# A change to a kernel

A Trainium2 kernel in raw Bass. Each change is traced through the code before it is run; then its result is given, and at the end why.

## The inputs

From the reference program:

~~~python
kernel_name = 'mk_xattn_seq_d4_seqx_r4_67b0c2'
~~~

The reference program's inputs, by name, type and shape:

~~~text
x: float32 [32, 128, 1024]
ctx_4096: float32 [32, 128, 1024]
mask_Bx1x4096_ff1: float32 [32, 1, 1024]
L0_xattn_W_in: float32 [384, 128]
L0_xattn_b_in: float32 [384]
L0_xattn_W_out: float32 [128, 128]
L0_xattn_b_out: float32 [128]
L1_xattn_W_in: float32 [384, 128]
L1_xattn_b_in: float32 [384]
L1_xattn_W_out: float32 [128, 128]
L1_xattn_b_out: float32 [128]
L2_xattn_W1: float32 [6, 6]
L2_xattn_g1: float32 [6]
L2_xattn_b1: float32 [6]
L2_xattn_W2: float32 [3, 6]
L2_xattn_g2: float32 [3]
L2_xattn_b2: float32 [3]
L2_xattn_W3: float32 [1, 3]
L2_xattn_g3: float32 [1]
L2_xattn_b3: float32 [1]
L3_xattn_W_in: float32 [384, 128]
L3_xattn_b_in: float32 [384]
L3_xattn_W_out: float32 [128, 128]
L3_xattn_b_out: float32 [128]
~~~

## The kernel

This version passes the check below. Parts that the changes do not touch are left out, as marked.

~~~python
from contextlib import ExitStack
import numpy as np
import concourse.bass as bass
from concourse import mybir
F32 = mybir.dt.float32
BF16 = mybir.dt.bfloat16
U16 = mybir.dt.uint16
ALU = mybir.AluOpType
ACT = mybir.ActivationFunctionType
AX = mybir.AxisListType
N, C, T = 32, 128, 1024
H, DH, CHUNK = 8, 16, 64
NT = T // 128
K, KP = 30, 32
ROUNDS = KP // 8
EPS = 1e-5
# ... lines 17 to 19 left out
LAYERS = 3
KEY_BUFS = 3
BPB = 2
BODY = N // BPB
BPD = 2
BODY_D = N // BPD
PAIRS = T // (2 * CHUNK)
BSTEPS = LAYERS * PAIRS
STEPS = BPB * BSTEPS
PASSES = BPB * LAYERS
TILES = BPB * NT
SPAN = STEPS // TILES
HALF = T // 2
# ... lines 33 to 42 left out
HOT_AT, FETCH_AT, SELECT_AT = 8, 10, 12
APART_AT, R2_AT, YX_AT, ABS_AT, RATIO_AT, ANGLE_AT, TURN_AT, SPH_AT = 34, 36, 39, 41, 42, 44, 46, 47
TAIL = SPH_AT + 1
GROUPS = 32
NF = NT * GROUPS
HALF_G = GROUPS // 2 * 24
TOP_PARTS = ("M0 m2 I0 i2", "R0 r2 M1 m3", "I1 i3 R1")
DIST_BUFS = 4
def real(i, r, per):
    return not isinstance(i, int) or 0 <= i * per + r < BODY * per
# ... lines 53 to 59 left out
        part = s % PAIRS - 2
# ... lines 61 to 82 left out
    at = (1 if not isinstance(i, int) else i) * (BPB if name == "xx" else PASSES) + rel
# ... lines 84 to 101 left out
def attention_and_neighbours(nc, dram, keep):
    with ExitStack() as es:
        def sb(name, shape, dt=F32):
            return es.enter_context(nc.sbuf_tensor(name, shape, dt))
        def ps(name, shape, dt=F32):
            return es.enter_context(nc.psum_tensor(name, shape, dt))
        counts = []
        def sem(name):
            counts.append(es.enter_context(nc.semaphore(name)))
            return counts[-1]
# ... lines 112 to 164 left out
        own = sb("own", [128, 3, NT, GROUPS])
# ... lines 166 to 176 left out
        hot, ay, ax, flag, sph = low_all, r2, r2m, r2, angle
# ... lines 178 to 181 left out
        SC = ps("SC", [128, 2, 512])
# ... lines 183 to 379 left out
            def squares(i, ub, h):
                bank = claim(i, ("xx", ub, h))
                landed(pe, ctx_in, i, ub)
                pe.wait_ge(squared, START + i * BPB + ub + 1)
                if h < 2:
                    pe.matmul(bank, half_neg[:, :], sq[:, h * HALF:(h + 1) * HALF], start=True, stop=True).then_inc(pj_ready, 1)
                    return
                for t in range(NT):
                    pe.matmul(bank[:, 8 + 3 * t:11 + 3 * t], ctx[:, ub % BPB, t * 128:(t + 1) * 128], perm3[:, :], start=True, stop=True)
                for t in range(NT):
                    last = pe.matmul(bank[:, t:t + 1], sq[:, t * 128:(t + 1) * 128], half_neg[:, 0:1], start=True, stop=True)
                last.then_inc(pj_ready, 1)
# ... lines 392 to 490 left out
        def _(act):
# ... lines 492 to 502 left out
            def squares(i, ub, h):
                bank, free = produced(i, ("xx", ub, h))
                if h < 2:
                    act.wait_ge(dist_row_ready, START + i * BPB + ub)
                    act.activation(vrow[:, h * HALF:(h + 1) * HALF], bank, ACT.Identity).then_inc(free, 1)
                    return
                act.activation(xcol[:, ub % BPB, :], bank[:, 0:32], ACT.Identity, scale=2.0).then_inc(free, 1)
                copied(act, i, ("xx", ub, 2))
                act.wait_ge(table_ready, at_least(i, START + i * BPB + ub - 1, START))
                act.activation(pts[:, ub % BPB, :], xcol[:, ub % BPB, 8:32], ACT.Identity, scale=0.5).then_inc(col_ready, 1)
# ... lines 513 to 528 left out
            def step(i, s):
# ... lines 530 to 537 left out
                if real(i, s, STEPS) and s % SPAN < 2:
# ... lines 539 to 541 left out
                    act.activation(dist[:, tt % DIST_BUFS, h * HALF:(h + 1) * HALF], PD[:, :], ACT.Identity, scale=2.0,
                                   bias=xcol[:, u, tt % NT:tt % NT + 1]).then_inc(pd_copied, 1)
                if real(i, s, STEPS):
# ... lines 545 to 547 left out
                    for g in range(8):
                        last = act.activation(prob[:, s % 4, g * CHUNK:(g + 1) * CHUNK], SC[:, s % 2, g * CHUNK:(g + 1) * CHUNK], ACT.Exp,
                                              bias=row_max[:, s % 2, g:g + 1], accum_out=row_sum[:, s % 2, g:g + 1])
# ... lines 551 to 557 left out
                if real(i, r, STEPS):
# ... lines 559 to 561 left out
                    act.activation(o_t[:, (r // 4) % 2, (r % 4) * 128:(r % 4 + 1) * 128], OP[:, r % 2, :], ACT.Identity,
                                   bias=b_in[:, (r // PAIRS) % LAYERS, 2:3]).then_inc(o_ready, 1)
# ... lines 564 to 568 left out
                for e in range(2):
                    at = lagging_tile(i, s, FETCH_AT + e)
# ... lines 571 to 616 left out
        def _(pool):
# ... lines 618 to 621 left out
            def split_row(i, ub, part, prior):
                row = dist_row[:, ub % BPB, :]
# ... lines 624 to 642 left out
                if part == SPLITS:
                    pool.tensor_copy(row[64:96, :], rest[64:96, :]).then_inc(dist_row_ready, 1)
# ... lines 645 to 647 left out
                pool.wait_ge(pool_split, START + (i * BPB + ub) * SPLITS + part + 1)
            def masked_keys(i, q):
                qw, qp = q // PAIRS, q % PAIRS
                if qp == 0:
                    copied(pool, i, ("k", qw, 0))
                    copied(pool, i, ("k", qw, 1))
                pool.wait_ge(scored, at_least(i, START + i * STEPS + q - KEY_BUFS + 1, START))
                for ch in range(2):
                    t0 = (2 * qp + ch) * CHUNK
                    kk = k_t[:, qw % 2, t0:t0 + CHUNK].unsqueeze(1).to_broadcast([128, 8, CHUNK])
                    hm = head_mask[:, :].unsqueeze(2).to_broadcast([128, 8, CHUNK])
                    last = pool.tensor_tensor(k_bd[:, q % KEY_BUFS, ch, :].rearrange("p (h k) -> p h k", h=8), kk, hm, ALU.mult)
# ... lines 660 to 665 stand in the diff
                    pr = prob[:, r % 4, :].rearrange("p (h k) -> p h k", h=8)
                    pool.tensor_tensor(pr, pr, row_rec[:, r % 2, :].unsqueeze(2).to_broadcast([128, 8, CHUNK]), ALU.mult).then_inc(normed, 1)
# ... lines 668 to 675 stand in the diff
                    h = (r % PAIRS) // 4
                    copied(pool, i, ("y", r // PAIRS, h))
                    half = slice(h * HALF, (h + 1) * HALF)
                    if jj == 0:
                        landed(pool, x_in, i, uu)
                    else:
                        pool.wait_ge(applied[0], START + i * BPB + uu + 1)
                    pool.tensor_tensor(y_b[:, y_half(r // PAIRS), half], y_b[:, y_half(r // PAIRS), half], xb[:, uu % BPB, half], ALU.add).then_inc(added, 1)
                r = s - LAG_BN
                if real(i, r, STEPS) and r % PAIRS == PAIRS - 1 and place(r)[0] < 2:
                    jj, uu = place(r)
                    norm = i * 2 * BPB + 2 * uu + jj
                    pool.wait_ge(moments_ready, START + norm + 1)
                    pool.wait_ge(applied[jj], START + i * BPB + uu)
                    alone(pool)
                    pool.tensor_scalar(rstd[:, jj, 0:1], moments[:, jj, 1:2], 1.0, EPS, ALU.mult, ALU.add).then_inc(pool_ln, 1)
                    pool.wait_ge(pool_ln, START + norm * 2 + 1)
                    pool.tensor_tensor(rstd[:, jj, 1:2], rstd[:, jj, 0:1], pow_half[:, :], ALU.pow).then_inc(pool_ln, 1)
                    pool.wait_ge(pool_ln, START + norm * 2 + 2)
# ... lines 695 to 699 left out
                at = lagging_tile(i, s, SELECT_AT)
# ... lines 701 to 703 left out
            def make_table(i, v):
# ... lines 705 to 715 left out
                src, dst = pts[:, v % BPB, :], table[:, v % BPB, :, :]
# ... lines 717 to 720 left out
                pool.tensor_copy(dst[:, 2, :], left[:, 1, :]).then_inc(table_ready, 1)
            def select(i, v, t):
# ... lines 723 to 730 left out
                mine = oh_b[:, t * GROUPS:(t + 1) * GROUPS, :].unsqueeze(3).to_broadcast([128, GROUPS, 8, 3])
# ... lines 732 to 802 left out
        def _(dve):
# ... lines 804 to 853 left out
            def step(i, s):
# ... lines 855 to 867 left out
                if real(i, r, STEPS) and r % 4 == 3:
# ... lines 869 to 879 left out
                    half = slice(h * HALF, (h + 1) * HALF)
# ... lines 881 to 887 left out
                if real(i, r, STEPS) and r % PAIRS == PAIRS - 1 and place(r)[0] < 2:
                    jj, uu = place(r)
                    norm = i * 2 * BPB + 2 * uu + jj
# ... lines 891 to 895 left out
                    dve.bn_aggr(moments[:, jj, :], stats[:, :, :]).then_inc(moments_ready, 1)
# ... lines 897 to 903 left out
                if v is not None:
# ... lines 905 to 907 left out
                    wide = [128, NF, 4, 2]
                    dve.tensor_tensor(oh_b[:, :, :].rearrange("p n (m two) -> p n m two", two=2), high[:, :, :].unsqueeze(2).to_broadcast(wide),
                                      iota8[:, :].rearrange("p (m two) -> p m two", two=2).unsqueeze(1).to_broadcast(wide), ALU.is_equal).then_inc(high_ready, 1)
                at = lagging_tile(i, s, HOT_AT)
# ... lines 912 to 936 left out
            def indices(i, v):
                b = i * BPB + v
                n = 0
                def link(ins):
                    nonlocal n
                    n += 1
                    ins.then_inc(low_step, 1)
                    dve.wait_ge(low_step, START + b * 2 + n)
                    alone(dve)
                here = nbr[:, v % BPB, :, :].rearrange("p t k -> p (t k)")
                dve.tensor_scalar(low_u[:, :], here, 127, None, ALU.bitwise_and)
                link(dve.transpose(nbr_t[:, :], here))
                dve.wait_ge(low_out, START + b * 64)
                dve.tensor_copy(low[:, :, :].rearrange("p t k -> p (t k)"), low_u[:, :]).then_inc(low_ready, 1)
                link(dve.tensor_scalar(high_u[:, :], nbr_t[:, :], 7, None, ALU.logical_shift_right))
# ... lines 952 to 970 stand in the diff
        def ps(name, shape, dt=F32):
# ... lines 972 to 1089 stand in the diff
            def link(ins):
                nonlocal n
# ... lines 1092 to 1199 stand in the diff
    with ExitStack() as es:
        def sb(name, shape, dt=F32):
            return es.enter_context(nc.sbuf_tensor(name, shape, dt))
        def ps(name, shape, dt=F32):
            return es.enter_context(nc.psum_tensor(name, shape, dt))
        counts = []
        def sem(name):
            counts.append(es.enter_context(nc.semaphore(name)))
            return counts[-1]
        ident = sb("d_ident", [128, 128])
        iota = sb("iota_a", [128, 128], BF16)
        minus_half = sb("d_minus_half", [128, 1])
        nb = sb("nb", [128, NT * KP], U16)
        nb_t = sb("nb_t", [128, NT * KP], U16)
        lo_u = sb("lo_u", [128, NT * KP], U16)
        hi_u = sb("hi_u", [128, NT * KP], U16)
        lo2 = sb("lo2", [128, BPD, NT, GROUPS, 2], BF16)
        hi2 = sb("hi2", [128, 2, QG, 2], BF16)
        iota_m = sb("iota_m", [128, 8], BF16)
        at_n = sb("at_n", [128, NT * KP])
        at_t = sb("at_t", [128, NT * KP])
        rest = sb("d_rest", [128, 2, NT * KP])
        at3 = sb("at3", [128, 3, 2, QG, 2], BF16)
        oh_a = sb("d_oh_a", [128, 2, GROUPS, 128], BF16)
# ... lines 1224 to 1233 stand in the diff
        DM = ps("DM", [128, DM_BANKS, 512])
        XT = ps("XT", [128, 2, 512])
        AG = ps("AG", [128, 2, 512])
        consts_in = sem("d_consts_in")
        x2_in = [sem(f"x2_in{u}") for u in range(BPD)]
        y3_in = [sem(f"y3_in{u}") for u in range(BPD)]
# ... lines 1240 to 1259 left out
        out_done = [sem(f"out_done{u}") for u in range(BPD)]
# ... lines 1261 to 1280 left out
        def _(sp):
            for dst, name in CONSTS:
                sp.dma_start(dst, dram[name]).then_inc(consts_in, 16)
            for u in range(BPD):
                sp.wait_ge(out_done[u], START)
                sp.dma_start(x2[:, u, :], dram["x2"][u]).then_inc(x2_in[u], 16)
                sp.dma_start(y3[:, u, :], dram["y3"][u]).then_inc(y3_in[u], 16)
# ... lines 1288 to 1298 left out
            def body(i, u):
                b = counter(i, u)
                spread_blocks(i, u, 1)
                if not is_first(i, u):
                    before, slot = counter(i, u - 1), (u - 1) % BPD
# ... lines 1304 to 1325 left out
        def _(pe):
# ... lines 1327 to 1446 left out
        def _(dve):
            dve.wait_ge(consts_in, START + 16 * len(CONSTS))
            def indices(b, u):
                n = 0
                def link(ins):
                    nonlocal n
                    n += 1
                    ins.then_inc(dstep, 1)
                    dve.wait_ge(dstep, START + b(D_STEPS, n))
# ... lines 1456 to 1459 left out
                wide = [128, NT * KP, 2]
# ... lines 1461 to 1463 left out
            def weights(b):
# ... lines 1465 to 1467 left out
            def spread(b, i, u, t):
                if t >= 2 or not is_first(i, u):
                    dve.wait_ge(dense_ready, START + b(2 * NT, 2 * (t - 1)))
                wide = [128, GROUPS, 64, 2]
# ... lines 1472 to 1474 left out
            def one_hot_blocks(b):
                wide = [128, 2 * QG, 4, 2]
                dve.tensor_tensor(oh_m[:, :, :, :].rearrange("p h c (m two) -> p (h c) m two", two=2),
                                  hi2[:, :, :, :].rearrange("p h c two -> p (h c) two").unsqueeze(2).to_broadcast(wide),
                                  iota_m[:, :].rearrange("p (m two) -> p m two", two=2).unsqueeze(1).to_broadcast(wide), ALU.is_equal).then_inc(oh_m_ready, 1)
            def compact_blocks(b, i, u, h):
# ... lines 1481 to 1484 left out
                wide = [128, QG, 4, 2]
# ... lines 1486 to 1490 left out
            def read_sum(b, u, hh):
                dve.wait_ge(summed, START + b(2, hh + 1))
                half = slice(hh * HALF, (hh + 1) * HALF)
                dve.tensor_tensor(y[:, u, half], AG[:, hh, :], y3[:, u, half], ALU.add).then_inc(read_out, 1)
            def first_half(i, u):
                b, j = counter(i, u), i if u >= 0 else i - 1
                dve.wait_ge(xy_ready, START + b(1, 1))
                dve.wait_ge(out_done[u % BPD], START + j * 16)
                read_sum(b, u % BPD, 0)
            def moments_of(b, u):
# ... lines 1501 to 1503 left out
                dve.bn_stats(stats[:, 1, :], y[:, u, HALF:T]).then_inc(dve_stats, 1)
# ... lines 1505 to 1507 left out
                dve.bn_aggr(moments[:, :], stats[:, :, :]).then_inc(moments_ready, 1)
# ... lines 1509 to 1526 left out
            weights(counter(0, 0))
            one_hot_blocks(counter(0, 0))
            for h in range(2):
                compact_blocks(counter(0, 0), 0, 0, h)
            all_batches(dve, body)
            first_half(BODY_D - 1, BPD - 1)
            moments_of(counter(BODY_D - 1, BPD - 1), BPD - 1)
D_STEPS = 4
def build(nc, dram):
# ... lines 1536 to 1542 stand in the diff
    return (np.asarray(a, np.float32).view(np.uint32) >> 16).astype(np.uint16)
def widened(bits):
    return (np.asarray(bits).astype(np.uint32) << 16).view(np.float32)
def constants():
    out = {"ident": np.eye(128, dtype=np.float32)}
    hm = np.zeros((C, H), np.float32)
    hm[np.arange(C), np.arange(C) // DH] = DH ** -0.5
    out["head_mask"] = hm
    pick = np.zeros((96, 128), np.float32)
    pick[[0, 32, 64]] = 1.0
    out["pick3"] = high_bits(pick)
    out["ones3"] = high_bits(np.ones((3, 128)))
    left, parts = np.float32(-1e9), []
    for _ in range(3):
        parts.append(widened(high_bits(left)))
        left = left - parts[-1]
    assert left == 0
    out["neg3"] = np.array(parts, np.float32).reshape(3, 1)
    out["half_neg"] = np.full((128, 128), -0.5, np.float32)
    out["pow_half"] = np.full((128, 1), -0.5, np.float32)
    out["perm3"] = np.eye(128, dtype=np.float32)[:, [0, 2, 1]]
# ... lines 1564 to 1572 stand in the diff
_LAYER_NAMES = ["L0_xattn", "L1_xattn", "L3_xattn"]
def kernel(**inputs):
    import concourse.bacc as _bacc
    from concourse.bass_utils import run_bass_kernel_spmd as _run
    nc = _bacc.Bacc("TRN2", target_bir_lowering=False, num_devices=1)
    arrays, dram = {}, {}
    def given(name, a):
        a = np.ascontiguousarray(a)
        arrays[f"in_{name}"] = a
        return nc.dram_tensor(f"in_{name}", a.shape, mybir.dt.from_np(a.dtype), kind="ExternalInput").ap()
# ... lines 1583 to 1590 left out
        dram[name] = given(name, np.asarray(inputs[f"L2_xattn_{name}"]).reshape(1, -1))
    for name, a in constants().items():
        dram[name] = given(name, a)
        if a.dtype == np.uint16:
            dram[name] = dram[name].bitcast(BF16)
    dram["low"] = nc.dram_tensor("low_scratch", (N, NT, GROUPS * 128), BF16, kind="Internal").ap()
    dram["sph"] = [nc.dram_tensor(f"sph_scratch{c}", (N, 128, NF), F32, kind="Internal").ap() for c in range(3)]
    dram["x2"] = nc.dram_tensor("x2_scratch", (N, C, T), F32, kind="Internal").ap()
    dram["y3"] = nc.dram_tensor("y3_scratch", (N, C, T), F32, kind="Internal").ap()
    dram["out"] = nc.dram_tensor("out", (N, C, T), F32, kind="ExternalOutput").ap()
# ... lines 1601 to 1603 left out
~~~

## The check

Each version is built for the chip and then run in the instruction-level simulator with its race detector on. The run must end, and the outputs must be finite and agree with the reference within bounds. A version can fail by a data race, a semaphore race, a deadlock, NaN or inf, wrong values, a read of memory that it has not written, or a refusal by the build. The simulator fills memory that was never written with NaN and refuses most reads of bytes that still belong to an earlier tile.

## Change 1, to the kernel above

~~~diff
--- before.py
+++ after.py
@@ -660,6 +660,8 @@
                 last.then_inc(kbd_ready, 1)
             def step(i, s):
                 u = s // BSTEPS
+                if real(i, s + KEY_BUFS - 1, STEPS) and real(i, s, STEPS):
+                    masked_keys(i, s + KEY_BUFS - 1)
                 r = s - LAG_SUM
                 if real(i, r, STEPS):
                     pool.wait_ge(recip_ready, START + i * STEPS + r + 1)
@@ -668,8 +670,6 @@
                 part = s % BSTEPS - SPLIT_AT
                 if real(i, s, STEPS) and 0 <= part <= SPLITS and real(i, u + 1, BPB):
                     split_row(i, u + 1, part, START + i * STEPS + r + 1)
-                if real(i, s + KEY_BUFS - 1, STEPS) and real(i, s, STEPS):
-                    masked_keys(i, s + KEY_BUFS - 1)
                 r = s - LAG_Y
                 if real(i, r, STEPS) and r % 4 == 3 and place(r)[0] < 2:
                     jj, uu = place(r)
@@ -952,19 +952,14 @@
                 dve.tensor_copy(high[:, :, :], high_u[:, :].unsqueeze(2).to_broadcast([128, NF, 2])).then_inc(high_pair, 1)
             mask_rows(0, 0)
             all_steps(dve, step)
-M_ALL = float(N * T * K)
-COLS = N * NF
-LOADS = 4
-PIECES = 8
-PIECE = COLS // PIECES
 SLOPE = 0.2
-SERIAL = ["sum1", "all1", "centred", "squares1", "sum_sq1", "all_sq1", "var1", "pow1", "u1",
-          "sum2", "all2", "mean2", "squares2", "sum_sq2", "all_sq2", "var2", "pow2", "shift2",
-          "sum3", "all3", "mean3", "squares3", "sum_sq3", "all_sq3", "var3", "pow3", "shift3",
-          "logit", "less_top", "exp"]
+ROWS, PIECES = 3 * N, 2 * K
+LOADS = (0, 4, 12, 20, K)
+PARTS_S = 4
+SHARE = N * NT // PARTS_S
+SERIAL = ["weights"] + [f"{what}{n}" for n in (1, 2, 3) for what in ("local", "mean", "spread", "var_sum", "var", "inv", "gain") + (("gained", "mixing", "mixed") if n == 1 else ())]
 def batch_norms(nc, dram, keep):
-    S = keep["sph"][:, :, :]
-    att = S[:, 1, :].rearrange("p (m k) -> p m k", k=KP)
+    att = keep["att"]
     with ExitStack() as es:
         def sb(name, shape, dt=F32):
             return es.enter_context(nc.sbuf_tensor(name, shape, dt))
@@ -972,118 +967,201 @@
             return es.enter_context(nc.psum_tensor(name, shape, dt))
         def sem(name):
             return es.enter_context(nc.semaphore(name))
+        S = sb("sph_rows", [ROWS, 4 * K * NF])
+        delta = sb("delta", [ROWS, N])
+        blocks = sb("blocks", [ROWS, ROWS])
+        even = sb("even", [128, 128])
+        chan = sb("chan", [ROWS, 3])
         w1 = sb("w1", [128, 6, 6])
         w2 = sb("w2", [128, 3, 6])
         w3 = sb("w3", [128, 3])
         gains = [sb(f"g{n}", [128, w]) for n, w in ((1, 6), (2, 3), (3, 1))]
         shifts = [sb(f"b{n}", [128, w]) for n, w in ((1, 6), (2, 3), (3, 1))]
-        counted = sb("counted", [128, 128])
-        minus_half = sb("minus_half", [128, 6])
-        part = sb("part", [128, 6, PIECES])
-        partial = sb("partial", [128, 6])
-        mean = sb("mean", [128, 3])
-        neg_mean = sb("neg_mean", [128, 3])
-        cov = sb("cov", [128, 9])
+        minus_half = sb("minus_half", [128, 2])
         w1s = sb("w1s", [128, 6])
         v1 = sb("v1", [128, 6, 3])
-        vc = sb("vc", [128, 6, 3, 3])
-        var = sb("var", [128, 6])
-        var_eps = sb("var_eps", [128, 6])
-        inv = sb("inv", [128, 6])
-        gain = sb("gain", [128, 6])
-        shift = sb("shift", [128, 6])
-        u1 = sb("u1", [128, 6, 3])
-        junk = sb("junk", [128, PIECE])
-        junk_a = sb("junk_a", [128, PIECE])
-        u = sb("u", [128, 2, PIECE])
-        h = sb("h", [128, 2, PIECE])
-        p2 = sb("p2", [128, 3, PIECE])
+        v1p = sb("v1p", [ROWS, 6, 3])
+        w2p = sb("w2p", [ROWS, 3, 2, 3])
+        w3p = sb("w3p", [ROWS, 3])
+        g1p = sb("g1p", [ROWS, 2, 3])
+        b1p = sb("b1p", [ROWS, 2, 3])
+        g2p = sb("g2p", [ROWS, 3])
+        b2p = sb("b2p", [ROWS, 3])
+        v1c = sb("v1c", [ROWS, 6])
+        w2c = sb("w2c", [ROWS, 3, 2])
+        w3c = sb("w3c", [ROWS, 1])
+        g1c = sb("g1c", [ROWS, 2])
+        b1c = sb("b1c", [ROWS, 2])
+        g2c = sb("g2c", [ROWS, 1])
+        b2c = sb("b2c", [ROWS, 1])
+        L1 = sb("L1", [ROWS, 2, 3, N])
+        L2 = sb("L2", [ROWS, 2, 3, N])
+        L3 = sb("L3", [ROWS, N])
+        v1q = sb("v1q", [ROWS, 2, 3, 3])
+        v1r = sb("v1r", [ROWS, 2, 3])
+        L1t = sb("L1t", [ROWS, 2, 3, N])
+        L2g = sb("L2g", [ROWS, 2, 3 * N])
+        mix = sb("mix", [ROWS, 3 * N])
+        h1 = sb("h1", [ROWS, 2, 2, 512])
+        st1 = sb("st1", [ROWS, 2, PIECES, 6])
+        st2 = sb("st2", [ROWS, 1, PIECES, 6])
+        st3 = sb("st3", [128, 1, 2 * NT, 6])
+        mv = sb("mv", [128, 2, 2])
+        mean = sb("mean", [128, 2])
+        off = sb("off", [128, 2])
+        var = sb("var", [128, 2])
+        var_eps = sb("var_eps", [128, 2])
+        inv = sb("inv", [128, 2])
+        gain = [sb(f"gain{n}", [128, w]) for n, w in ((1, 2), (2, 1), (3, 1))]
+        shift = [sb(f"shift{n}", [128, w]) for n, w in ((1, 2), (2, 1), (3, 1))]
         top = sb("top", [128, N * NT])
         total = sb("total", [128, N * NT])
-        SUM = ps("SUM", [128, 16])
+        Z = ps("Z", [128, 6, 512])
+        SUM = ps("SUM", [128, 512])
+        MIX = ps("MIX", [128, 512])
         par_in = sem("par_in")
-        sph_in = [sem(f"sph_in{c}") for c in range(3)]
+        sph_in = [sem(f"sph_in{x}") for x in range(len(LOADS) - 1)]
         serial = sem("serial")
-        lin = sem("lin")
-        lrelued = sem("lrelued")
-        used_h = sem("used_h")
-        act_g = sem("act_g")
-        used_g = sem("used_g")
         dlink = sem("c_dlink")
         plink = sem("c_plink")
-        alink = sem("c_alink")
+        z1_ready = sem("z1_ready")
+        z1_read = sem("z1_read")
+        h1_ready = sem("h1_ready")
+        z2_ready = sem("z2_ready")
+        z2_kept = sem("z2_kept")
+        h2_ready = sem("h2_ready")
+        z3_ready = sem("z3_ready")
+        z3_kept = sem("z3_kept")
+        z3_seen = sem("z3_seen")
+        u2_ready = sem("u2_ready")
+        u3_ready = sem("u3_ready")
+        lowered = sem("lowered")
+        powered = sem("powered")
         block = es.enter_context(nc.Block())
         def wait(eng, name):
             eng.wait_ge(serial, SERIAL.index(name) + 1)
         def mark(ins):
             ins.then_inc(serial, 1)
+        runs = S[:, :].rearrange("p (r k e n) -> p r k e n", r=4, k=K, e=2)
         def piece(x):
-            return slice(x * PIECE, (x + 1) * PIECE)
-        small = [(w1[:, :, :].rearrange("p a b -> p (a b)"), "W1"), (w2[:, :, :].rearrange("p a b -> p (a b)"), "W2"), (w3[:, :], "W3")]
-        small += [(gains[n][:, :], f"g{n + 1}") for n in range(3)] + [(shifts[n][:, :], f"b{n + 1}") for n in range(3)]
-        NPAR = len(small) + 1
+            return runs[:, :, x // 2, x % 2, :]
+        def row(k, t):
+            return runs[:, t % 4, k, t // 4, :]
+        rows_of_tile = att[:, :, :].rearrange("p (b t) k -> p t k b", t=NT)
+        halves = ((0, 16), (16, K))
+        params = [(w1[:, :, :].rearrange("p a b -> p (a b)"), "W1"), (w2[:, :, :].rearrange("p a b -> p (a b)"), "W2"), (w3[:, :], "W3")]
+        params += [(gains[n][:, :], f"g{n + 1}") for n in range(3)] + [(shifts[n][:, :], f"b{n + 1}") for n in range(3)]
+        tables = [(delta[:, :], "delta"), (blocks[:, :], "blocks"), (even[:, :], "even"), (chan[:, :], "chan")]
+        NPAR = len(params) + len(tables)
         @block.sync
         def _(sp):
-            for c in range(3):
-                sp.dma_start(S[:, c, :].rearrange("p (n k) -> p n k", n=N), dram["sph"][c].rearrange("n p k -> p n k")).then_inc(sph_in[c], 16)
-            for dst, name in small:
+            for dst, name in params:
                 sp.dma_start(dst, dram[name].broadcast_to([128, dst.shape[1]])).then_inc(par_in, 16)
-            sp.dma_start(counted[:, :], dram["counted"]).then_inc(par_in, 16)
+            for dst, name in tables:
+                sp.dma_start(dst, dram[name]).then_inc(par_in, 16)
+            for x, (k0, k1) in enumerate(zip(LOADS, LOADS[1:])):
+                for c in range(3):
+                    for q in range(4):
+                        src = dram["sph"][c].rearrange("n (q k) f -> n q k f", q=4)[:, q, k0:k1, :]
+                        dst = S[N * c:N * (c + 1), (q * K + k0) * NF:(q * K + k1) * NF].rearrange("p (k f) -> p k f", f=NF)
+                        sp.dma_start(dst, src).then_inc(sph_in[x], 16)
             sp.wait_ge(par_in, 16 * NPAR)
         @block.tensor
         def _(pe):
             pe.wait_ge(par_in, 16 * NPAR)
-            for before, name, cols in (("sum1", "all1", 3), ("sum_sq1", "all_sq1", 6), ("sum2", "all2", 3), ("sum_sq2", "all_sq2", 3),
-                                       ("sum3", "all3", 1), ("sum_sq3", "all_sq3", 1)):
-                wait(pe, before)
-                mark(pe.matmul(SUM[:, 0:cols], counted[:, :], partial[:, 0:cols], start=True, stop=True))
+            wait(pe, "weights")
+            def first_layer(y, x, half, bank):
+                pe.matmul(Z[0:ROWS, bank, :].rearrange("p (q n) -> p q n", q=4), L1[:, half, :, :].rearrange("p j b -> p (j b)"), piece(x), start=True, stop=True).then_inc(z1_ready, 1)
+            def across(n, rows, width):
+                mean_of = blocks if rows == ROWS else even
+                wait(pe, f"local{n}")
+                mark(pe.matmul(SUM[0:rows, 0:width], mean_of[:, :], mv[0:rows, 0:width, 0], start=True, stop=True))
+                wait(pe, f"spread{n}")
+                mark(pe.matmul(SUM[0:rows, 2:2 + width], mean_of[:, :], off[0:rows, 0:width], start=True, stop=True))
+            for y in range(2 * PIECES):
+                x, half = y // 2, y % 2
+                if half == 0 and x % 2 == 0 and x // 2 in LOADS:
+                    pe.wait_ge(sph_in[LOADS.index(x // 2)], 12 * 16)
+                if y >= 6:
+                    pe.wait_ge(z1_read, y - 5)
+                first_layer(y, x, half, y % 6)
+            across(1, ROWS, 2)
+            for x in range(PIECES + 1):
+                if x < PIECES:
+                    if x < 2:
+                        pe.wait_ge(z1_read, 2 * PIECES)
+                    else:
+                        pe.wait_ge(h1_ready, 2 * (x - 1))
+                    for half in range(2):
+                        first_layer(2 * x + half, x, half, 2 * (x % 2) + half)
+                if x == 1:
+                    wait(pe, "gained1")
+                    for half in range(2):
+                        last = pe.matmul(MIX[0:ROWS, 0:ROWS], L1t[:, half, :, :].rearrange("p c b -> p (c b)"), L2g[:, half, :], start=(half == 0), stop=(half == 1))
+                    mark(last)
+                    wait(pe, "mixed1")
+                x -= 1
+                if x >= 0:
+                    if x >= 2:
+                        pe.wait_ge(z2_kept, x - 1)
+                    pe.matmul(Z[0:ROWS, 4 + x % 2, :].rearrange("p (q n) -> p q n", q=4), mix[:, :], piece(x), start=True, stop=False)
+                    pe.wait_ge(h1_ready, 2 * x + 2)
+                    for half in range(2):
+                        last = pe.matmul(Z[0:ROWS, 4 + x % 2, :], L2[:, half, :, :].rearrange("p o b -> p (o b)"), h1[:, x % 2, half, :],
+                                         start=False, stop=(half == 1))
+                    last.then_inc(z2_ready, 1)
+            across(2, ROWS, 1)
+            for n in range(2 * NT):
+                t, (k0, k1) = n // 2, halves[n % 2]
+                pe.wait_ge(h2_ready, t + 1)
+                if n < 6:
+                    pe.wait_ge(z2_kept, PIECES)
+                else:
+                    pe.wait_ge(z3_kept, n - 5)
+                    pe.wait_ge(z3_seen, n - 5)
+                for k in range(k0, k1):
+                    last = pe.matmul(Z[:, n % 6, (k - k0) * N:(k - k0 + 1) * N], row(k, t), L3[:, :], start=True, stop=True)
+                last.then_inc(z3_ready, 1)
+            across(3, 128, 1)
         @block.gpsimd
         def _(pool):
             pool.memset(minus_half[:, :], -0.5).then_inc(plink, 1)
             pool.wait_ge(plink, 1)
-            n = 1
-            for name in ("1", "2", "3"):
-                wait(pool, "var" + name)
-                pool.tensor_scalar(var_eps[:, :], var[:, :], 1.0, EPS, ALU.mult, ALU.add).then_inc(plink, 1)
-                n += 1
-                pool.wait_ge(plink, n)
-                mark(pool.tensor_tensor(inv[:, :], var_eps[:, :], minus_half[:, :], ALU.pow))
+            for n, (rows, width) in enumerate(((ROWS, 2), (ROWS, 1), (128, 1))):
+                wait(pool, f"var{n + 1}")
+                pool.tensor_scalar(var_eps[0:rows, 0:width], var[0:rows, 0:width], 1.0, EPS, ALU.mult, ALU.add).then_inc(plink, 1)
+                pool.wait_ge(plink, n + 2)
+                mark(pool.tensor_tensor(inv[0:rows, 0:width], var_eps[0:rows, 0:width], minus_half[0:rows, 0:width], ALU.pow))
         @block.scalar
         def _(act):
-            n = 0
-            def squares(width, centre=False):
-                nonlocal n
-                for c in range(width):
-                    for x in range(PIECES):
-                        mean_c = {"bias": neg_mean[:, c:c + 1]} if centre else {}
-                        last = act.activation(junk_a[:, :], S[:, c, piece(x)], ACT.Square, accum_out=part[:, c, x:x + 1], **mean_c)
-                        if (c, x) == (width - 1, PIECES - 1):
-                            mark(last)
-                        else:
-                            n += 1
-                            last.then_inc(alink, 1)
-                            act.wait_ge(alink, n)
             act.wait_ge(par_in, 16 * NPAR)
-            wait(act, "centred")
-            squares(3)
-            wait(act, "u1")
-            for y in range(6 * PIECES):
-                x, j = y // 6, y % 6
-                act.wait_ge(lrelued, max(y - 1, 0))
-                act.activation(u[:, y % 2, :], S[:, 0, piece(x)], ACT.Identity, scale=u1[:, j, 0:1], bias=shifts[0][:, j:j + 1]).then_inc(lin, 1)
-            wait(act, "mean2")
-            squares(3, centre=True)
-            wait(act, "shift2")
-            for y in range(3 * PIECES):
-                x, o = y // 3, y % 3
-                act.wait_ge(lrelued, 6 * PIECES + max(y - 1, 0))
-                act.activation(u[:, y % 2, :], S[:, o, piece(x)], ACT.Identity, scale=gain[:, o:o + 1], bias=shift[:, o:o + 1]).then_inc(act_g, 1)
-            wait(act, "mean3")
-            squares(1, centre=True)
-            wait(act, "shift3")
-            mark(act.activation(S[:, 0, :], S[:, 0, :], ACT.Identity, scale=gain[:, 0:1], bias=shift[:, 0:1]))
-            wait(act, "less_top")
-            mark(act.activation(S[:, 1, :], S[:, 1, :], ACT.Exp))
+            wait(act, "gain1")
+            for y in range(2 * PIECES):
+                x, half = y // 2, y % 2
+                act.wait_ge(z1_ready, 2 * PIECES + y + 1)
+                if x >= 2:
+                    act.wait_ge(z2_ready, x - 1)
+                act.activation(h1[:, x % 2, half, :], Z[0:ROWS, 2 * (x % 2) + half, :], ACT.Relu, scale=gain[0][0:ROWS, half:half + 1],
+                               bias=shift[0][0:ROWS, half:half + 1]).then_inc(h1_ready, 1)
+            wait(act, "gain2")
+            for t in range(NT + 1):
+                if t < NT:
+                    act.activation(runs[:, t % 4, :, t // 4, :], runs[:, t % 4, :, t // 4, :], ACT.Identity, scale=gain[1][0:ROWS, 0:1],
+                                   bias=shift[1][0:ROWS, 0:1]).then_inc(u2_ready, 1)
+                for m in range(2 * t - 2, 2 * t):
+                    if m >= 0:
+                        (k0, k1) = halves[m % 2]
+                        act.wait_ge(z3_ready, m + 1)
+                        act.activation(rows_of_tile[:, m // 2, k0:k1, :], Z[:, m % 6, 0:(k1 - k0) * N].rearrange("p (k b) -> p k b", b=N),
+                                       ACT.Identity).then_inc(z3_kept, 1)
+            wait(act, "gain3")
+            for x in range(PARTS_S):
+                mine = att[:, x * SHARE:(x + 1) * SHARE, 0:K]
+                act.activation(mine, mine, ACT.Identity, scale=gain[2][:, 0:1], bias=shift[2][:, 0:1]).then_inc(u3_ready, 1)
+            for x in range(PARTS_S):
+                mine = att[:, x * SHARE:(x + 1) * SHARE, 0:K]
+                act.wait_ge(lowered, x + 1)
+                act.activation(mine, mine, ACT.Exp).then_inc(powered, 1)
         @block.vector
         def _(dve):
             n = 0
@@ -1092,108 +1170,95 @@
                 n += 1
                 ins.then_inc(dlink, 1)
                 dve.wait_ge(dlink, n)
-            link(dve.memset(var[:, :], 1.0))
             dve.wait_ge(par_in, 16 * NPAR)
             link(dve.tensor_reduce(w1s[:, :], w1[:, :, 3:6], AX.X, ALU.add))
             link(dve.tensor_tensor(v1[:, :, :], w1[:, :, 0:3], w1[:, :, 3:6], ALU.add))
             link(dve.scalar_tensor_tensor(v1[:, :, :], w1s[:, :].unsqueeze(2).to_broadcast([128, 6, 3]), -1.0 / 3.0, v1[:, :, :], ALU.mult, ALU.add))
-            for c in range(3):
-                dve.wait_ge(sph_in[c], 16)
-                last = dve.tensor_reduce(partial[:, c:c + 1], S[:, c:c + 1, :], AX.X, ALU.add)
+            def own_block(dst, spread, src):
+                wide = list(spread.shape)
+                mine = chan[:, :]
+                for _ in range(len(wide) - 2):
+                    mine = mine.unsqueeze(1)
+                link(dve.tensor_tensor(spread, src, mine.to_broadcast(wide), ALU.mult))
+                link(dve.tensor_reduce(dst, spread, AX.X, ALU.add))
+            own_block(v1c[:, :], v1p[:, :, :], v1[0:ROWS, :, :])
+            own_block(w2c[:, :, :], w2p[:, :, :, :], w2[0:ROWS, :, :].rearrange("p o (h j) -> p o h j", h=2))
+            own_block(w3c[:, :], w3p[:, :], w3[0:ROWS, :])
+            own_block(g1c[:, :], g1p[:, :, :], gains[0][0:ROWS, :].rearrange("p (h j) -> p h j", h=2))
+            own_block(b1c[:, :], b1p[:, :, :], shifts[0][0:ROWS, :].rearrange("p (h j) -> p h j", h=2))
+            own_block(g2c[:, :], g2p[:, :], gains[1][0:ROWS, :])
+            own_block(b2c[:, :], b2p[:, :], shifts[1][0:ROWS, :])
+            own_block(v1r[:, :, :], v1q[:, :, :, :], v1[0:ROWS, :, :].rearrange("p (h j) c -> p h c j", h=2))
+            link(dve.tensor_scalar(g1c[:, :], g1c[:, :], 1.0 - SLOPE, None, ALU.mult))
+            link(dve.tensor_scalar(b1c[:, :], b1c[:, :], 1.0 - SLOPE, None, ALU.mult))
+            wide = [ROWS, 6, N]
+            dve.tensor_tensor(L1t[:, :, :, :].rearrange("p h c b -> p (h c) b"), delta[:, :].unsqueeze(1).to_broadcast(wide),
+                              v1r[:, :, :].rearrange("p h c -> p (h c)").unsqueeze(2).to_broadcast(wide), ALU.mult)
+            dve.tensor_tensor(L1[:, :, :, :].rearrange("p h j b -> p (h j) b"), delta[:, :].unsqueeze(1).to_broadcast(wide),
+                              v1c[:, :].unsqueeze(2).to_broadcast(wide), ALU.mult)
+            wide = [ROWS, 3, N]
+            for half in range(2):
+                dve.tensor_tensor(L2[:, half, :, :], delta[:, :].unsqueeze(1).to_broadcast(wide),
+                                  w2c[:, :, half].unsqueeze(2).to_broadcast(wide), ALU.mult)
+            mark(dve.tensor_scalar(L3[:, :], delta[:, :], w3c[:, 0:1], None, ALU.mult))
+            for y in range(2 * PIECES):
+                dve.wait_ge(z1_ready, y + 1)
+                dve.bn_stats(st1[:, y % 2, y // 2, :], Z[0:ROWS, y % 6, :]).then_inc(z1_read, 1)
+            def norm(which, st, rows, width, g, b):
+                dve.wait_ge({1: z1_read, 2: z2_kept, 3: z3_seen}[which], {1: 2 * PIECES, 2: PIECES, 3: 2 * NT}[which])
+                for w in range(width):
+                    last = dve.bn_aggr(mv[0:rows, w, :], st[:, w, :, :].rearrange("p x s -> p (x s)"))
+                mark(last)
+                wait(dve, f"mean{which}")
+                at = (slice(0, rows), slice(0, width))
+                link(dve.tensor_copy(mean[at], SUM[0:rows, 0:width]))
+                link(dve.tensor_tensor(off[at], mv[0:rows, 0:width, 0], mean[at], ALU.subtract))
+                link(dve.tensor_tensor(off[at], off[at], off[at], ALU.mult))
+                mark(dve.tensor_tensor(off[at], off[at], mv[0:rows, 0:width, 1], ALU.add))
+                wait(dve, f"var_sum{which}")
+                mark(dve.tensor_copy(var[at], SUM[0:rows, 2:2 + width]))
+                wait(dve, f"inv{which}")
+                link(dve.tensor_tensor(gain[which - 1][at], inv[at], g, ALU.mult))
+                link(dve.tensor_tensor(shift[which - 1][at], mean[at], gain[which - 1][at], ALU.mult))
+                mark(dve.tensor_tensor(shift[which - 1][at], b, shift[which - 1][at], ALU.subtract))
+            norm(1, st1, ROWS, 2, g1c[:, :], b1c[:, :])
+            for half in range(2):
+                last = dve.tensor_scalar(L2g[:, half, :], L2[:, half, :, :].rearrange("p o b -> p (o b)"), gain[0][0:ROWS, half:half + 1], SLOPE / (1.0 - SLOPE),
+                                         ALU.mult, ALU.mult)
             mark(last)
-            wait(dve, "all1")
-            link(dve.tensor_scalar(mean[:, :], SUM[:, 0:3], 1.0 / M_ALL, None, ALU.mult))
-            for c in range(3):
-                last = dve.tensor_scalar(S[:, c, :], S[:, c, :], mean[:, c:c + 1], None, ALU.subtract)
-            mark(last)
-            wait(dve, "centred")
-            for m, (a, b) in enumerate(((0, 1), (0, 2), (1, 2))):
-                for x in range(PIECES):
-                    link(dve.tensor_tensor_reduce(junk[:, :], S[:, a, piece(x)], S[:, b, piece(x)], 1.0, 0.0, ALU.mult, ALU.add,
-                                                  part[:, 3 + m, x:x + 1]))
-            wait(dve, "squares1")
-            mark(dve.tensor_reduce(partial[:, :], part[:, :, :], AX.X, ALU.add))
-            wait(dve, "all_sq1")
-            scale = 1.0 / M_ALL
-            dve.tensor_scalar(cov[:, 0:9:4], SUM[:, 0:3], scale, None, ALU.mult)
-            dve.tensor_scalar(cov[:, 1:3], SUM[:, 3:5], scale, None, ALU.mult)
-            dve.tensor_scalar(cov[:, 3:7:3], SUM[:, 3:5], scale, None, ALU.mult)
-            dve.tensor_scalar(cov[:, 5:6], SUM[:, 5:6], scale, None, ALU.mult)
-            link(dve.tensor_scalar(cov[:, 7:8], SUM[:, 5:6], scale, None, ALU.mult))
-            full = [128, 6, 3, 3]
-            link(dve.tensor_tensor(vc[:, :, :, :], v1[:, :, :].unsqueeze(3).to_broadcast(full),
-                                   cov[:, :].rearrange("p (a b) -> p a b", a=3).unsqueeze(1).to_broadcast(full), ALU.mult))
-            link(dve.tensor_tensor(vc[:, :, :, :], vc[:, :, :, :], v1[:, :, :].unsqueeze(2).to_broadcast(full), ALU.mult))
-            mark(dve.tensor_reduce(var[:, :], vc[:, :, :, :].rearrange("p j a b -> p j (a b)"), AX.X, ALU.add))
-            wait(dve, "pow1")
-            link(dve.tensor_tensor(gain[:, :], inv[:, :], gains[0][:, :], ALU.mult))
-            mark(dve.tensor_tensor(u1[:, :, :], v1[:, :, :], gain[:, :].unsqueeze(2).to_broadcast([128, 6, 3]), ALU.mult))
-            wait(dve, "u1")
-            for y in range(6 * PIECES + 1):
-                x, j = y // 6, y % 6
-                if y < 6 * PIECES:
-                    dve.wait_ge(lin, y + 1)
-                    link(dve.scalar_tensor_tensor(u[:, y % 2, :], S[:, 1, piece(x)], u1[:, j, 1:2], u[:, y % 2, :], ALU.mult, ALU.add))
-                    link(dve.scalar_tensor_tensor(u[:, y % 2, :], S[:, 2, piece(x)], u1[:, j, 2:3], u[:, y % 2, :], ALU.mult, ALU.add))
-                    dve.scalar_tensor_tensor(h[:, y % 2, :], u[:, y % 2, :], SLOPE, u[:, y % 2, :], ALU.mult, ALU.max).then_inc(lrelued, 1)
-                y -= 1
-                x, j = y // 6, y % 6
-                if y >= 0:
-                    dve.wait_ge(lrelued, y + 1)
-                    if y:
-                        dve.wait_ge(used_h, y)
-                    for o in range(3):
-                        dst = S[:, o, piece(x)] if j == 5 else p2[:, o, :]
-                        if j == 0:
-                            last = dve.tensor_scalar(dst, h[:, y % 2, :], w2[:, o, j:j + 1], None, ALU.mult)
-                        else:
-                            last = dve.scalar_tensor_tensor(dst, h[:, y % 2, :], w2[:, o, j:j + 1], p2[:, o, :], ALU.mult, ALU.add)
-                    last.then_inc(used_h, 1)
-            dve.wait_ge(used_h, 6 * PIECES)
-            def norm(name, width):
-                mark(dve.tensor_reduce(partial[:, 0:width], S[:, 0:width, :], AX.X, ALU.add))
-                wait(dve, "all" + name)
-                mark(dve.tensor_scalar(neg_mean[:, 0:width], SUM[:, 0:width], -1.0 / M_ALL, None, ALU.mult))
-                wait(dve, "squares" + name)
-                mark(dve.tensor_reduce(partial[:, 0:width], part[:, 0:width, :], AX.X, ALU.add))
-                wait(dve, "all_sq" + name)
-                mark(dve.tensor_scalar(var[:, 0:width], SUM[:, 0:width], 1.0 / M_ALL, None, ALU.mult))
-                wait(dve, "pow" + name)
-                g, b = gains[int(name) - 1], shifts[int(name) - 1]
-                link(dve.tensor_tensor(gain[:, 0:width], inv[:, 0:width], g[:, 0:width], ALU.mult))
-                link(dve.tensor_tensor(shift[:, 0:width], neg_mean[:, 0:width], gain[:, 0:width], ALU.mult))
-                mark(dve.tensor_tensor(shift[:, 0:width], shift[:, 0:width], b[:, 0:width], ALU.add))
-            norm("2", 3)
-            for y in range(3 * PIECES):
-                x, o = y // 3, y % 3
-                dve.wait_ge(act_g, y + 1)
-                dve.scalar_tensor_tensor(h[:, y % 2, :], u[:, y % 2, :], SLOPE, u[:, y % 2, :], ALU.mult, ALU.max).then_inc(lrelued, 1)
-                dve.wait_ge(lrelued, 6 * PIECES + y + 1)
-                if y:
-                    dve.wait_ge(used_g, y)
-                if o == 0:
-                    last = dve.tensor_scalar(S[:, 0, piece(x)], h[:, y % 2, :], w3[:, o:o + 1], None, ALU.mult)
-                else:
-                    last = dve.scalar_tensor_tensor(S[:, 0, piece(x)], h[:, y % 2, :], w3[:, o:o + 1], S[:, 0, piece(x)], ALU.mult, ALU.add)
-                last.then_inc(used_g, 1)
-            dve.wait_ge(used_g, 3 * PIECES)
-            norm("3", 1)
-            wait(dve, "logit")
-            link(dve.scalar_tensor_tensor(S[:, 0, :], S[:, 0, :], SLOPE, S[:, 0, :], ALU.mult, ALU.max))
+            wait(dve, "mixing1")
+            mark(dve.tensor_copy(mix[:, :], MIX[0:ROWS, 0:ROWS]))
             for x in range(PIECES):
-                last = dve.transpose(S[:, 1, piece(x)], S[:, 0, piece(x)])
-            link(last)
-            logit = att[:, :, 0:K]
-            wide = [128, N * NT, K]
-            link(dve.tensor_reduce(top[:, :], logit, AX.X, ALU.max))
+                dve.wait_ge(z2_ready, x + 1)
+                dve.bn_stats(st2[:, 0, x, :], Z[0:ROWS, 4 + x % 2, :])
+                dve.tensor_copy(piece(x).rearrange("p r (q g) -> p r q g", q=4),
+                                Z[0:ROWS, 4 + x % 2, :].rearrange("p (q r g) -> p r q g", q=4, r=4)).then_inc(z2_kept, 1)
+            norm(2, st2, ROWS, 1, g2c[:, :], b2c[:, :])
+            for t in range(NT + 1):
+                if t < NT:
+                    dve.wait_ge(u2_ready, t + 1)
+                    u2 = runs[:, t % 4, :, t // 4, :]
+                    dve.scalar_tensor_tensor(u2, u2, SLOPE, u2, ALU.mult, ALU.max).then_inc(h2_ready, 1)
+                for m in range(2 * t - 2, 2 * t):
+                    if m >= 0:
+                        k0, k1 = halves[m % 2]
+                        dve.wait_ge(z3_ready, m + 1)
+                        dve.bn_stats(st3[:, 0, m, :], Z[:, m % 6, 0:(k1 - k0) * N]).then_inc(z3_seen, 1)
+            norm(3, st3, 128, 1, gains[2][:, :], shifts[2][:, :])
+            wide = [128, SHARE, K]
             dve.memset(att[:, :, K:KP], 0.0)
-            mark(dve.tensor_tensor(logit, logit, top[:, :].unsqueeze(2).to_broadcast(wide), ALU.subtract))
-            wait(dve, "exp")
-            dve.memset(att[:, :, K:KP], 0.0)
-            link(dve.tensor_reduce(total[:, :], logit, AX.X, ALU.add))
-            link(dve.reciprocal(total[:, :], total[:, :]))
-            link(dve.tensor_tensor(att[:, :, 0:K], logit, total[:, :].unsqueeze(2).to_broadcast(wide), ALU.mult))
-    keep["att"] = att
+            for x in range(PARTS_S):
+                own = slice(x * SHARE, (x + 1) * SHARE)
+                dve.wait_ge(u3_ready, x + 1)
+                link(dve.scalar_tensor_tensor(att[:, own, 0:K], att[:, own, 0:K], SLOPE, att[:, own, 0:K], ALU.mult, ALU.max))
+                link(dve.tensor_reduce(top[:, own], att[:, own, 0:K], AX.X, ALU.max))
+                dve.tensor_tensor(att[:, own, 0:K], att[:, own, 0:K], top[:, own].unsqueeze(2).to_broadcast(wide), ALU.subtract).then_inc(lowered, 1)
+            for x in range(PARTS_S):
+                own = slice(x * SHARE, (x + 1) * SHARE)
+                dve.wait_ge(powered, x + 1)
+                link(dve.tensor_reduce(total[:, own], att[:, own, 0:K], AX.X, ALU.add))
+                link(dve.reciprocal(total[:, own], total[:, own]))
+                dve.tensor_tensor(att[:, own, 0:K], att[:, own, 0:K], total[:, own].unsqueeze(2).to_broadcast(wide), ALU.mult)
 DM_BANKS = 4
 QG = NT // 2 * GROUPS
 def neighbour_sum(nc, dram, keep):
@@ -1224,10 +1289,11 @@
         oh_m = sb("oh_m", [128, 2, QG, 8], BF16)
         compact = sb("compact", [128, 2, 3, QG, 8], BF16)
         placed = sb("placed", [128, 2, 4, 3, QG, 8], BF16)
-        spare = [keep["sph"][:, c, 8 * HALF:8 * HALF + 4 * T].rearrange("p (w u n) -> p w u n", w=2, u=BPD) for c in (0, 2)]
-        x2, y3 = spare[0][:, 0], spare[0][:, 1]
-        x2_t, y = spare[1][:, 0].rearrange("p u (t c) -> p u t c", t=NT), spare[1][:, 1]
-        dense = [keep["sph"][:, c, 0:8 * HALF].rearrange("p (m n) -> p m n", m=8) for c in (0, 2)]
+        x2 = sb("d_x2", [128, BPD, T])
+        y3 = sb("d_y3", [128, BPD, T])
+        x2_t = sb("x2_t", [128, BPD, NT, 128])
+        y = sb("d_y", [128, BPD, T])
+        dense = [sb(f"dense{c}", [128, 8, HALF]) for c in range(2)]
         stats = sb("d_stats", [128, 2, 6])
         moments = sb("d_moments", [128, 2])
         rstd = sb("d_rstd", [128, 3])
@@ -1536,7 +1602,7 @@
     with ExitStack() as es:
         keep = {"nbr": es.enter_context(nc.sbuf_tensor("nbr_all", [128, N, NT * KP], U16))}
         attention_and_neighbours(nc, dram, keep)
-        keep["sph"] = es.enter_context(nc.sbuf_tensor("sph_all", [128, 3, COLS], F32))
+        keep["att"] = es.enter_context(nc.sbuf_tensor("att_all", [128, N * NT, KP], F32))
         batch_norms(nc, dram, keep)
         neighbour_sum(nc, dram, keep)
 def high_bits(a):
@@ -1564,9 +1630,10 @@
     out["turns"] = np.tile(np.array([SIGN_TIE, np.pi / 2], np.float32), (128, 1))
     out["iota8"] = high_bits(np.tile(np.arange(8, dtype=np.float32)[None, :], (128, 1)))
     out["iota_p"] = np.arange(128, dtype=np.float32).reshape(128, 1)
-    counted = np.ones((4, 32, 128), np.float32)
-    counted[:, K:] = 0.0
-    out["counted"] = counted.reshape(128, 128)
+    out["delta"] = np.tile(np.eye(N, dtype=np.float32), (3, 1))
+    out["blocks"] = np.kron(np.eye(3, dtype=np.float32), np.full((N, N), 1.0 / N, np.float32))
+    out["even"] = np.full((128, 128), 1.0 / 128, np.float32)
+    out["chan"] = np.repeat(np.eye(3, dtype=np.float32), N, axis=0)
     out["iota_a"] = high_bits(np.tile(np.arange(128, dtype=np.float32)[None, :], (128, 1)))
     out["iota_m"] = high_bits(np.tile(np.arange(8, dtype=np.float32)[None, :], (128, 1)))
     return out
~~~

### Trace

1. The hunks in order.
 - Pool `step`: `masked_keys(i, s + KEY_BUFS - 1)` moves ahead of the `normed` multiply and `split_row`.
 - The constants become ROWS=96, PIECES=60, LOADS=(0,4,12,20,30), PARTS_S=4, SHARE=64, and there is a new SERIAL list.
 - `batch_norms` is rewritten: S [96, 30720], Z (6 PSUM banks), SUM, MIX, and the z1/z2/z3, u2/u3, lowered and powered semaphores.
 - `neighbour_sum` gives x2, y3, x2_t, y and dense their own tensors.
 - `build` allocates `att_all` in place of `sph_all`.
 - `constants` gains delta, blocks, even and chan, and loses counted.

2. Pool move. With q = s+2 the wait is `scored` ≥ START + i*STEPS + s, the same value as before. `split_row` takes `START + i * STEPS + r + 1` with r = s - LAG_SUM. That r is still assigned before it, because the moved lines assign no r. Could the earlier wait on `copied(pool, i, ("k", qw, 0))` now stand in front of a `normed` that the k projection needs? The PE and ACT step order is left out, so this stays open and no fault is shown.

3. Space. In `batch_norms`, S is 30720*4 = 122,880, att 32,768 and nbr 16,384. h1 is 8,192, st1 to st3 4,704, L1/L2/L1t/L2g 3,072 and top and total 2,048; the rest is under 4 KiB. The total is near 193,000 of about 212,800.
 `neighbour_sum`, in bytes rounded up to 32:
 - ident 512, iota 256, minus_half 32, four index tensors 2,048: 2,848.
 - lo2 2,048, hi2 1,024, iota_m 32: 5,952.
 - at_n, at_t, rest 4,096 and at3 3,072: 13,120.
 - oh_a 16,384, oh_m 4,096, compact 12,288, placed 49,152: 95,040.
 - x2, y3, x2_t, y 32,768, dense 32,768, small 128: 160,704.
 - att and nbr 49,152: 209,856.
 This fits under about 212,800. The old total was 95,040 + 128 + 98,304 + 16,384, the same figure. PSUM is 6+1+1 = 8 banks.

4. Loads. DRAM partition q*32+k goes to S column (q*30+k)*256+f, and `runs` reads r=q, e=t//4, n=(t%4)*32+g. Each sph_in[x] takes 3*4 = 12 DMAs, and PE waits `12 * 16` at k = 0, 4, 12 and 20. Only the full count is used. All shapes of delta [96,32], blocks [96,96], even [128,128] and chan [96,3] match their tensors.

5. Weights. `own_block` broadcasts chan and reduces over j; each step is linked. L1, L1t, L2 and L3 follow, and the mark on L3 comes last on the same queue. PE waits for "weights".

6. First pass, y = 0..119, bank y%6. At y=6 PE waits z1_read ≥ 1, so bank 0 has been read. At y=119 it waits 114, the read of y=113, which is bank 5. DVE waits z1_ready y+1. `norm(1)` waits z1_read ≥ 120 before `bn_aggr`, covering its own stats writes.

7. Serial order: weights 1, local1 2 (DVE), mean1 3 (PE), spread1 4, var_sum1 5, var1 6, inv1 7 (Pool, plink ≥ 2), gain1 8, gained1 9, mixing1 10 (PE), mixed1 11 (DVE), local2 12. Each marker waits on its predecessor, directly or through its own queue. No count is skipped.

8. Algebra. g1c and b1c are scaled by 0.8, so h1 = 0.8*relu(u). L2g uses gain*0.25, so mix carries 0.2*u without its constant, and the second norm removes the constant. MIX pairs (c,b) with (o,b') and has the right operand order. Values look right.

9. Second pass. x=0 writes banks 0 and 1 after z1_read 120; x=1 writes 2 and 3, then mixes, then does piece 0 into bank 4 after h1_ready 2. At x=2 PE waits h1_ready 2, and ACT y=4 waits z2_ready 1 before reusing h1 slot 0. Piece 2 waits z2_kept 1 before bank 4. The last trip, x=60, does only piece 59 and waits h1_ready 120. DVE overwrites piece(x) only after z2_ready x+1, and PE issues both reads of that piece earlier. No cycle. The copy's (q r g) to (r q g) order makes `row(k,t)` the 128 points of tile t.

10. Third layer. For n=0..15, bank n%6, PE waits h2_ready t+1, then z2_kept 60 or z3_kept and z3_seen n-5. At n=15 it has z3_kept ≥ 10. Reuse against PE is closed.

11. Who reads one bank at the same time? ACT does `act.wait_ge(z3_ready, m + 1)` and reads `Z[:, m % 6, ...]`. DVE does `dve.wait_ge(z3_ready, m + 1)` and runs `bn_stats` on the same `Z[:, m % 6, ...]`. For m=0 both start at z3_ready 1, on all 128 partitions. Neither waits for the other's z3_kept or z3_seen. The Trainium skill's page "PSUM — Partial Sum Buffer" states that a ScalarE read against a VectorE read of one bank and quadrant collides too. In phase two DVE did both reads itself; here nothing orders them. This is an unordered bank conflict at the first tile.

12. Now the att bytes. ACT writes `rows_of_tile[:, m // 2, k0:k1, :]` with `.then_inc(z3_kept, 1)`. Then it runs `wait(act, "gain3")` and reads `att[:, x * SHARE:(x + 1) * SHARE, 0:K]` in place. Does gain3 imply z3_kept 16? gain3 comes from DVE after `z3_seen` 16, mean3, var_sum3 and inv3. z3_kept is waited only by PE, up to 10. The writes m=12..15 (tiles 6, 7) have no completed-wait before ACT reads them; with b*8+t indexing, every share of 64 rows holds those tiles. Queue order alone is not completion. The removed `act.wait_ge(alink, n)` guarded ACT against its own earlier writes, which shows the care the kernel takes elsewhere. This is a second missing order.

13. The remaining softmax is ordered: u3_ready to DVE, links between lrelu, max and subtract, lowered to ACT, powered back. The zero memset touches only columns 30 and 31. In `neighbour_sum` the new tensors keep the old shapes; the lines that use `keep["att"]` there are left out.

14. Weighing: values, counts, space and slots hold. Two orderings are missing in the third layer: ACT and DVE reading one PSUM bank together, met first at m=0, and ACT re-reading att without z3_kept 16. Both are unordered accesses to the same memory. A simulator that accepts reads against reads could pass the first, and one that takes ACT as self-ordered could pass the second. The forecast is a data race.

Verdict before the run: it fails with a data race (chance of passing: 27 in 100).

### Result

The version failed with a data race.

~~~text
PsumBankConflict: PSUM bank conflict (core 0): Activation READ(Z) and the earlier DVE READ(Z) both use PSUM bank 0, partitions 0-31, and nothing orders them: the earlier instruction is DVE instruction #5731 and engine Activation is only synchronized with DVE instructions through #5729.
Prior Instruction I-22676 : DVE BNStats wait:S[z3_ready]>=1 out=[dt.float32@st3_set:[[96, 128], [1, 6]]] in=[dt.float32@Z_set:[[3072, 128], [1, 512]]]  update:S[z3_seen]++1
Current Instruction I-22110 : ACT Activation wait:S[z3_ready]>=1 out=[dt.float32@att_all_set:[[8192, 128], [1, 16], [256, 32]]] in=[dt.float32@Z_set:[[3072, 128], [1, 512]], 0, 1, 0] func=ActivationFunctionType.Identity  update:S[z3_kept]++1
~~~

## Trying a fix

Step 11 found this fault: DVE #5731, the `bn_stats` of m=0, and the ACT copy both wait only for z3_ready ≥ 1 and read Z bank 0. ACT must wait for `z3_seen`. Step 12's missing wait for `z3_kept` 16 before the in-place pass over att is mended too.

~~~diff
--- before.py
+++ after.py
@@ -1153,7 +1153,9 @@
                         (k0, k1) = halves[m % 2]
                         act.wait_ge(z3_ready, m + 1)
+                        act.wait_ge(z3_seen, m + 1)
                         act.activation(rows_of_tile[:, m // 2, k0:k1, :], Z[:, m % 6, 0:(k1 - k0) * N].rearrange("p (k b) -> p k b", b=N),
                                        ACT.Identity).then_inc(z3_kept, 1)
             wait(act, "gain3")
+            act.wait_ge(z3_kept, 2 * NT)
             for x in range(PARTS_S):
                 mine = att[:, x * SHARE:(x + 1) * SHARE, 0:K]
~~~

DVE now reads each bank first, ACT second, and PE refills it only after both counts. No cycle arises: DVE in trip t needs u2_ready t+1, which ACT gives before its waits of that trip, and never waits for z3_kept in the loop. All 16 copies increment z3_kept, so the second wait can be met. No count or space changes. The left-out uses of `keep["att"]` and later phases, not yet simulated, remain the main risk. Chance of passing: 77 in 100.

The patched version passed the check.

The run bears out the forecast: both waits can be met, and no later fault shows in the check; nothing was run on a chip. The patch cures the conflict and gives up the overlap of the ACT copy with DVE's `bn_stats` for the same m. No run tested the `z3_kept` wait alone, so that hunk is not proven. Beside the new wait, ACT's kept `z3_ready` wait and PE's `z3_seen` wait add no order.

## Why change 1 failed

The rule is in the message and in the Trainium skill's PSUM page: two engines may not use one bank and quadrant together, reads against reads included. Before the change, `SUM` was the one PSUM tensor of `batch_norms`. PE wrote it, DVE alone read it, and the `SERIAL` marks ordered the two.

A chip would be harmed where the reads overlap: the page reports that ScalarE-read with VectorE-read raised the collision in every execute, and that colliding readers mostly get wrong data.

The trace in hindsight. The forecast of a data race was right, and step 11 decided it.

A slip, in step 9: "does piece 0 into bank 4 after h1_ready 2". The `mix` matmul with `start=True` goes into bank 4 before `pe.wait_ge(h1_ready, 2 * x + 2)`; only the two `L2` matmuls follow it. The same step's "both reads of that piece" counts too few: in the second pass three matmuls read a piece, one for each half of the first layer and the `mix` matmul, and all three are issued before the one that increments `z2_ready`. Step 5's "reduces over j" does not hold for every call: `own_block` reduces the last axis, which for `v1c` is the input channel c.

Step 12's second gap, ACT re-reading `att` without `z3_kept` 16, is not shown by a run of its own: the run stopped at the bank conflict, and the patched version closes both places at once. From the code the gap is real, since "gain3" implied `z3_seen` 16 but `z3_kept` no further than 12.

Step 2 rested on left-out lines; the patched version keeps the same Pool order and passed, which settles its deadlock doubt in the simulator.

To carry over. When a new stage lets ScalarE and VectorE both access one bank and quadrant of PSUM, check that a wait, or a chain of waits, orders one engine's access after the other's completion: a shared ready semaphore alone leaves two reads unordered, and reads collide too.
